# A change to a kernel

A Trainium2 kernel in raw Bass. Each change is traced through the code before it is run; then its result is given, and at the end why.

## The inputs

From the reference program:

~~~python
kernel_name = 'mk_vit_tower_d1_tok_img256_r4_2e78d6'
~~~

The reference program's inputs, by name, type and shape:

~~~text
x: float32 [4, 64, 64, 64]
L0_tok_qkv_w: float32 [192, 64]
L0_tok_qkv_b: float32 [192]
L0_tok_proj_w: float32 [64, 64]
L0_tok_proj_b: float32 [64]
L0_attn_norm_w: float32 [64]
L0_attn_in_proj_w: float32 [256, 64]
L0_attn_conv_w: float32 [128, 1, 4]
L0_attn_conv_b: float32 [128]
L0_attn_A_log: float32 [128, 16]
L0_attn_projB_w: float32 [16, 128]
L0_attn_projC_w: float32 [16, 128]
L0_attn_projDelta_w: float32 [128, 128]
L0_attn_projDelta_b: float32 [128]
L0_attn_D: float32 [128]
L0_attn_out_proj_w: float32 [64, 128]
L0_ffn_router_w1: float32 [64, 32]
L0_ffn_router_b1: float32 [32]
L0_ffn_router_w2: float32 [32, 6]
L0_ffn_router_b2: float32 [6]
L0_ffn_expert_w1: float32 [6, 64, 64]
L0_ffn_expert_b1: float32 [6, 64]
L0_ffn_expert_w2: float32 [6, 64, 64]
L0_ffn_expert_b2: float32 [6, 64]
L0_ffn_expert_w3: float32 [6, 64, 64]
L0_ffn_expert_b3: float32 [6, 64]
~~~

## The kernel

This version passes the check below. Parts that the changes do not touch are left out, as marked.

~~~python
from contextlib import ExitStack
import numpy as np
import concourse.bass as bass
from concourse import mybir
F32 = mybir.dt.float32
F32R = mybir.dt.float32r
BF16 = mybir.dt.bfloat16
ALU = mybir.AluOpType
ACT = mybir.ActivationFunctionType
X_AXIS = mybir.AxisListType.X
B, IMG, C = 4, 64, 64
HEADS, HD, WIN = 8, 8, 8
# ... lines 13 to 21 left out
E, EP, RH = 6, 3, 32
# ... lines 23 to 26 left out
KEPT = [("ident", 128), ("wq", 128), ("wq2", 128), ("wk", 128), ("wk2", 128), ("wv", 128), ("bias_qk", 4),
        ("cos", 64), ("sin", 64), ("wp", 128), ("conv_b", 1), ("delta_b", 1),
        ("wdelta", 128), ("wb", 128), ("wc", 128), ("y_sel", 128),
        ("w_out", 64), ("rw1", 2 * RH), ("rb2", E), ("rev", E),
        ("ew1", 2 * EP * 128), ("eb1", EP), ("ew2", EP * 128), ("eb2", EP), ("ew3", EP * C),
        ("keep", NCH + 1), ("headmask", 8)]
ONCE = [("bv_rep", 128), ("wp_row", 64), ("normw", 1), ("conv_in", 128), ("conv_tap", 256), ("z_in", 128),
        ("d_skip", 1), ("a_log", NU), ("rb1", 1), ("rw2", E)]
APART = [("eb3", NW * C)]
PACKED = KEPT + ONCE + APART
SELECT = [("unit_sel", 8 * 128), ("w_sel", EP * 128)]
def columns(plan):
    at, out = 0, {}
    for name, n in plan:
        out[name] = (at, at + n)
        at += n
    return out, at
COL, N_PACKED = columns(PACKED)
SEL, N_SELECT = columns(SELECT)
N_KEPT = sum(n for _, n in KEPT)
N_ONCE = sum(n for _, n in ONCE)
A_USES = [("xT", 0), ("k", 1), ("q", 0), ("k2", 1), ("q2", 0), ("v0", 0), ("v1", 1)]
A_USES += [(f"S{_w}", _w % 2) for _w in range(NW)] + [("top", 0)]
for _w in range(NW):
    A_USES += [(f"T{_w}", 1 - _w % 2), (f"P{_w}", 1 - _w % 2)]
O_USES = [("oT", 0), ("proj", 0)]
B_USES = [(n, int(n == "z1")) for n in ("n0", "n1", "conv0", "conv1", "z0", "z1", "d0", "d1", "c0", "c1")]
PAIRED = (0, 3, 1, 4, 2, 5)
W_USES = [(f"wb_{_j}", 0) for _j in PAIRED]
G_USES = [(f"{_n}_{_e}", 0) for _e in range(EP) for _n in ("h1", "h2")]
F_USES = [(n, 0) for n in ("mo", "fT", "r", "lg", "h1_0", "h2_0", "h1_1", "h2_1", "h1_2", "h2_2", "wT", "outT", "out")]
LAYERS = ("h1_0", "h2_0", "h1_1", "h2_1", "h1_2", "h2_2")
LAYERS_PE = {15 + _i: _n for _i, _n in enumerate(LAYERS)}
LAYERS_ACT = {16 + _i: _n for _i, _n in enumerate(LAYERS)}
# ... lines 61 to 66 stand in the diff
    def at(self, chunk, k):
        return max(chunk * self.per + k, 0)
class Use:
    def __init__(self, bank, filled, drained, index):
        self.bank, self.index = bank, index
        self.fills, self.drains = filled, drained
        self.filled, self.drained = filled.sem, drained.sem
    def opens(self, chunk):
        return self.drains.at(chunk, self.index)
    def full(self, chunk):
        return self.fills.at(chunk, self.index + 1)
    def empty(self, chunk):
        return self.drains.at(chunk, self.index + 1)
def tower(nc, x, packed, select, out):
    with ExitStack() as ctx:
        def sb(name, shape, dt=F32):
            return ctx.enter_context(nc.sbuf_tensor(name, shape, dt))
        def sem(name):
            return ctx.enter_context(nc.semaphore(name))
        def sig(name, per):
            return Signal(sem(name), per)
        psum = [ctx.enter_context(nc.psum_tensor(f"bank{i}", [128, 512], F32)) for i in range(8)]
        decay_ps, b_ps, y_ps = psum[0:2], psum[2], psum[3]
        def bank_uses(stage, uses, first):
            count = [sum(b == bank for _, b in uses) for bank in range(max(b for _, b in uses) + 1)]
            signals = [(Signal(sem(f"{stage}_filled{b}"), n), Signal(sem(f"{stage}_drained{b}"), n))
                       for b, n in enumerate(count)]
            return {name: Use(psum[first + b], *signals[b], [n for n, x in uses if x == b].index(name))
                    for name, b in uses}
        A = bank_uses("a", A_USES, 4)
        Bk = bank_uses("b", B_USES, 6)
        W = bank_uses("w", W_USES, 6)
        G = bank_uses("g", G_USES, 6)
        F = bank_uses("f", F_USES, 7)
        O = bank_uses("o", O_USES, 7)
# ... lines 102 to 108 stand in the diff
        d_col = sb("d_col", [128, 1])
        a_neg = sb("a_neg", [128, NU])
        h_bias = sb("h_bias", [128, C])
        rw2_2 = sb("rw2_2", [2 * RH, 2 * E])
        rb1_2 = sb("rb1_2", [2 * RH, 1])
        xin = sb("xin", [128, 8, C])
        xT = sb("xT", [128, NW * 64])
        rot = sb("rot", [128, 4, 512])
        q_diag = sb("q_diag", [128, NW, 128])
        k_heads = sb("k_heads", [128, NW, HEADS, 64])
        v_diag = sb("v_diag", [128, NW, 8, 18])
# ... lines 120 to 125 stand in the diff
        att = sb("att", [128, NW, C])
        hid = sb("hid", [128, NW, C])
        cen = sb("cen", [128, NW, C])
        sq = sb("sq", [128, NW, C])
        lnx = cen
        xn = sq
        attT = sq[:, :, :].rearrange("p w c -> p (w c)")
        h_ln = sb("h_ln", [128, 2, NW, C])
        st_a = sb("st_a", [128, 20, NW])
        xnT = sb("xnT", [128, 3 + CH])
        xz = sb("xz", [128, 2, 4, BAND])
        delta, ex_d, ln_d, xdel = (sb(n, [128, CH]) for n in ("delta", "ex_d", "ln_d", "xdel"))
        c_rep = sb("c_rep", [128, CH])
        dl = sb("dl", [128, 4, BAND])
        xd = sb("xd", [128, 8, BAND])
        hs = sb("hs", [128, 4, BAND])
        hc = sb("hc", [128, 8, BAND])
        state = sb("state", [128, NU])
        y_gated = sb("y_gated", [128, NW, 2, 64])
        h1 = sb("h1", [128, NW, C])
        fcen = sb("fcen", [128, NW, C])
        fsq = sb("fsq", [128, NW, C])
        fn = fsq
        st_f = sb("st_f", [128, 20, NW])
# ... lines 150 to 156 stand in the diff
        outT = fT
        e1 = sb("e1", [128, 2, 512])
        wb = e1
        ew = sb("ew", [128, 2 * EP, 512])
        rh = ew[0:2 * RH, 2 * EP - 1, :]
        res = sb("res", [128, NW, C])
        staging = hc[:, 0:2, :].rearrange("p a b -> p (a b)")
        once = hc[:, 3:5, :].rearrange("p a b -> p (a b)")
        def col(name, a=0, b=None):
            lo, hi = COL[name]
            lo2, hi2 = lo + a, hi if b is None else lo + b
            if lo >= N_KEPT:
                return once[:, lo2 - N_KEPT:hi2 - N_KEPT]
            return wts[:, lo2:hi2]
        def rows(name, n, a=0, b=None):
            return col(name, a, b)[0:n]
        loaded, staged, placed, opened = sem("loaded"), sem("staged"), sem("placed"), sem("opened")
        setup_pe, setup_act, setup_dve, setup_pool = sem("setup_pe"), sem("setup_act"), sem("setup_dve"), sem("setup_pool")
        x_in = sig("x_in", 32)
        roped = sig("roped", 2)
        top_ready = sig("top_ready", 1)
        heads_in = sig("heads_in", 12 * 16)
        heads_act = sig("heads_act", HEADS // 2)
        rec_ready = sig("rec_ready", 1)
        att_ready = sig("att_ready", 1)
        ln1_dve = sig("ln1_dve", 2)
        ln1_act = sig("ln1_act", 7)
        ln1_pool = sig("ln1_pool", 15)
        tail_kept = sig("tail_kept", 1)
        silu_ready = sig("silu_ready", 1)
        soft_act = sig("soft_act", 2)
        soft_dve = sig("soft_dve", 1)
# ... lines 189 to 199 left out
        gated = sig("gated", 2)
        skipped = sig("skipped", 2)
# ... lines 202 to 206 left out
        weighed = sig("weighed", 2 * EP)
# ... lines 208 to 213 left out
        def has(k):
            return 0 <= k < NCH
# ... lines 216 to 225 left out
        def _(sp):
# ... lines 227 to 298 left out
            at = SEL["w_sel"][0]
            src = select[0:2 * E, at:at + EP * 128]
            sp.wait_ge(setup_pool, 1)
            sp.dma_start(staging[0:2 * E, 0:EP * 128], src).then_inc(staged, 16)
            dst = staging[2 * E:4 * E, EP * 128:2 * EP * 128].rearrange("p (e h c) -> p e h c", e=EP, h=2)
            src = src.rearrange("p (e h c) -> p e h c", e=EP, h=2)
            for half in range(2):
                sp.dma_start(dst[:, :, half, :], src[:, :, 1 - half, :]).then_inc(staged, 16)
            sp.wait_ge(loaded, 32)
            sp.dma_start(col("z_in")[64:128], packed[0:64, COL["z_in"][0]:COL["z_in"][1]]).then_inc(staged, 16)
            for half in range(2):
                p = slice(RH * half, RH * half + RH)
                sp.dma_start(rb1_2[p, :], packed[0:RH, bias:bias + 1], allow_slow_non_contiguous=True).then_inc(placed, 16)
            sp.wait_ge(setup_dve, 2)
            for half in range(2):
                p = slice(RH * half, RH * half + RH)
                sp.dma_start(rw2_2[p, E * half:E * half + E], packed[0:RH, lo:hi]).then_inc(placed, 16)
                b3 = COL["eb3"][0]
                for part in range(2):
                    at = E * (2 * half + part)
                    sp.dma_start(eb3_2[at:at + E, half, :], packed[0:E, b3:b3 + C]).then_inc(placed, 16)
                p, other = slice(64 * half, 64 * half + 64), slice(64 - 64 * half, 128 - 64 * half)
                lo, hi = COL["ew3"]
                sp.dma_start(ew3_x[p, :], packed[other, lo:hi]).then_inc(placed, 16)
                lo, hi = COL["eb2"]
                sp.dma_start(eb2_x[p, :], packed[other, lo:hi], allow_slow_non_contiguous=True).then_inc(placed, 16)
                lo, hi = COL["rw2"]
            rounds(body)
            sp.wait_ge(stored.sem, stored.at(NCH - 1, 256))
        @block.tensor
        def _(pe):
            ident = col("ident")
            def spread_b(k, q, h):
                if h == 0:
                    pe.wait_ge(silu_ready.sem, silu_ready.at(k, 1))
# ... lines 334 to 339 stand in the diff
                    pe.wait_ge(skipped.sem, skipped.at(k, h + 1))
                for g in range(4):
                    n = 4 * quad + g
                    pe.wait_ge(weighted.sem, weighted.at(k, n + 1))
                    last = pe.matmul(y_ps[32 * g:32 * g + 32, :], col("y_sel", 32 * i, 32 * i + 32), hc[:, n % 8, :],
                                     start=False, stop=True, skip_group_check=True)
                last.then_inc(y_quads.sem, 1)
            def fill(use, k):
                if use.index or past(k - 1):
                    pe.wait_ge(use.drained, use.opens(k))
            def keys_queries(k, names, weights):
                uses = [A[name] for name in names]
                for use in uses:
                    fill(use, k)
                if names[0] == "k":
                    pe.wait_ge(A["xT"].drained, A["xT"].empty(k))
                for crossed, use in enumerate(uses):
                    for half in range(2):
                        p, to = slice(64 * half, 64 * half + 64), 64 * (half ^ crossed)
                        last = pe.matmul(use.bank[to:to + 64, :], col(weights[crossed], 64 * half, 64 * half + 64)[p], xT[p, :],
                                         start=True, stop=True)
                    last.then_inc(use.filled, 1)
            def attend_first(k, s):
                if s == 1:
                    keys_queries(k, ("k", "q"), ("wk", "wq"))
                if s == 3:
                    keys_queries(k, ("k2", "q2"), ("wk2", "wq2"))
                if s == 18:
                    use = A["top"]
                    fill(use, k)
                    pe.wait_ge(A["S7"].drained, A["S7"].empty(k))
                    pe.transpose(use.bank[0:64, 0:128], neg_max[:, :, :], ident).then_inc(use.filled, 1)
# ... lines 372 to 429 left out
            def turned(k, w):
# ... lines 431 to 434 left out
                for hp in range(4):
# ... lines 436 to 438 left out
                    last = pe.matmul(use.bank[:, at], top_sel[:, row:row + 2, :], top_row[:, :],
                                     start=False, stop=True, skip_group_check=True)
# ... lines 441 to 496 left out
            def experts(k, n):
# ... lines 498 to 504 left out
                    last.then_inc(use.filled, 1)
                if n == 12:
                    use = F["fT"]
                    fill(use, k)
                    if has(k + 2):
                        pe.wait_ge(Bk["z1"].drained, Bk["z1"].empty(k + 2))
                    if has(k + 3):
                        pe.wait_ge(O["proj"].drained, O["proj"].empty(k + 3))
                    pe.wait_ge(ln2_pool.sem, ln2_pool.at(k, 7))
                    for i in range(4):
                        last = pe.transpose(use.bank[:, 128 * i:128 * i + 128], fn[:, 2 * i:2 * i + 2, :], ident)
                    last.then_inc(use.filled, 1)
                if n == 13:
                    use = F["r"]
                    fill(use, k)
                    pe.matmul(use.bank[0:2 * RH, :], col("rw1"), fT[:, :], start=True, stop=True).then_inc(use.filled, 1)
                if n == 14:
                    use = F["lg"]
                    fill(use, k)
                    for i in range(4):
                        last = pe.matmul(use.bank[:, 2 * E * i:2 * E * i + 2 * E], rh[:, 128 * i:128 * i + 128],
                                         rw2_2[:, :], start=True, stop=True)
                    last.then_inc(use.filled, 1)
                if n == 22:
                    use = F["wT"]
                    fill(use, k)
                    pe.wait_ge(route_dve.sem, route_dve.at(k, 25))
                    for i in range(4):
                        last = pe.transpose(use.bank[0:4 * E, 128 * i:128 * i + 128],
                                            w_parts[:, 2 * i:2 * i + 2, :, :].bitcast(F32), ident)
                    last.then_inc(use.filled, 1)
                if n == 25:
# ... lines 537 to 543 stand in the diff
                        layer3(k, e)
                if n == SLOTS + 1:
                    use = F["out"]
                    fill(use, k)
                    for i in range(4):
                        last = pe.transpose(use.bank[:, 128 * i:128 * i + 128], outT[:, 128 * i:128 * i + 128], ident)
                    last.then_inc(use.filled, 1)
            def weights(k, n, before, chunk):
                if 23 <= n < 23 + 2 * EP:
                    j = PAIRED[n - 23]
                    use = W[f"wb_{j}"]
                    fill(use, k)
                    if n == 23:
                        pe.wait_ge(before.drained, before.empty(chunk))
                        pe.wait_ge(F["wT"].drained, F["wT"].empty(k))
                    pe.matmul(use.bank[:, :], w_sel[:, j, :], wT[:, :], start=True, stop=True)\
                      .then_inc(use.filled, 1)
            def layers(k, n, before):
                name = LAYERS_PE.get(n)
                if name:
                    what, e = name.split("_")
                    if what == "h1":
                        layer1(k, int(e), before)
                    else:
                        layer2(k, int(e))
            def layer1(k, e, before):
                uses = F[f"h1_{e}"], G[f"h1_{e}"]
                for use in uses:
                    fill(use, k)
                if e == 0 and before:
                    pe.wait_ge(before[0].drained, before[0].empty(before[1]))
                for s, use in enumerate(uses):
                    p, at = slice(64 * s, 64 * s + 64), 128 * (EP * s + e)
                    pe.matmul(use.bank[:, :], col("ew1", at, at + 128)[p], fT[p, :], start=True, stop=True)\
                      .then_inc(use.filled, 1)
            def layer2(k, e):
                uses = F[f"h2_{e}"], G[f"h2_{e}"]
                for use in uses:
                    fill(use, k)
                for s, use in enumerate(uses):
                    for par in range(2):
                        p, to, at = slice(64 * par, 64 * par + 64), 64 * (par ^ s), 128 * e + 64 * par
                        last = pe.matmul(use.bank[to:to + 64, :], col("ew2", at, at + 64)[p], e1[p, s, :],
                                         start=True, stop=True)
                    last.then_inc(use.filled, 1)
            def layer3(k, e):
                use = F["outT"]
                pe.wait_ge(weighed.sem, weighed.at(k, 2 * e + 2))
                for s in range(2):
                    w3 = ew3_x[:, C * e:C * e + C] if s else col("ew3", C * e, C * e + C)
                    last = pe.matmul(use.bank[64 * s:64 * s + 64, :], w3, ew[:, EP * s + e, :],
                                     start=False, stop=True, skip_group_check=True)
                if e == EP - 1:
                    last.then_inc(use.filled, 1)
            def body(c, odd):
                before_layers = ((Bk["d1"], c + 1) if has(c + 1) else (Bk["c1"], c) if has(c) else
                                 (W["wb_5"], c - 2) if has(c - 2) else None)
# ... lines 601 to 606 stand in the diff
                        spread_b(c + 1, 1 - odd, 0)
                    if has(k):
                        attend_first(k, s)
                    if has(c - 2):
                        experts(c - 2, SLOTS + n)
                    if has(c - 1) and n == 1:
                        collect(c - 1, 1 - odd, 7)
                    if has(c) and n % 4 == 1 and n >= 5:
                        collect(c, odd, (n - 5) // 4)
                    if has(c):
                        second(c, odd, n)
                    if has(c - 1):
                        experts(c - 1, n)
                    if has(c + 1):
                        prepare(c + 1, 1 - odd, n)
                    if has(k):
                        attend(k, s)
                    if has(c + 2):
                        project(c + 2, n)
                    if has(c - 1):
                        layers(c - 1, n, before_layers)
                        weights(c - 1, n, *before_weights)
            pe.wait_ge(loaded, 32)
            pe.matmul(y_ps[:, :], ident, wts[:, 0:BAND], start=True, stop=True).then_inc(opened, 1)
# ... lines 631 to 638 stand in the diff
        def _(act):
            def tables(name):
                act.preload_act_table_set(name)
            def copy(out_, in_):
                return act.activation(out_, in_, ACT.Copy)
            def decay(k, n):
                g = group(n)
                act.wait_ge(dl_in[n % 4].sem, dl_in[n % 4].at(k, 16 * (n // 4) + 16))
                if n > 1 or past(k - 1):
                    act.wait_ge(scanned.sem, scanned.at(k, n - 1))
                act.activation(decay_ps[n % 2][:, :], dl[:, n % 4, :], ACT.Exp, scale=a_neg[:, g:g + 1])\
                   .then_inc(decayed.sem, 1)
            def values_out(k, s):
                if s == 18:
                    use = A["top"]
                    act.wait_ge(use.filled, use.full(k))
                    copy(top_row[0:64, :], use.bank[0:64, 0:128]).then_inc(use.drained, 1)
                for w in range(NW):
                    if s == AT["P"][w] + 1:
                        use = A[f"P{w}"]
                        act.wait_ge(use.filled, use.full(k))
                        if w == 0 and past(k - 1):
                            act.wait_ge(att_ready.sem, att_ready.at(k - 1, 1))
                        copy(pv[:, w, :, :], use.bank[:, 0:72].rearrange("p (h c) -> p h c", h=HEADS)).then_inc(use.drained, 1)
                for w in range(NW):
                    if s == AT["T"][w] + 1:
                        use = A[f"T{w}"]
                        act.wait_ge(use.filled, use.full(k))
                        act.activation(probsT[:, w % 2, :], use.bank[:, :], ACT.Exp, scale=SCALE).then_inc(use.drained, 1)
            def attend(k, s):
                if s == 0:
                    use = A["xT"]
                    act.wait_ge(use.filled, use.full(k))
                    copy(xT[:, :].rearrange("p (w i j) -> p w i j", w=NW, i=WIN),
                         use.bank[:, :].rearrange("p (i w j) -> p w i j", w=NW, i=WIN)).then_inc(use.drained, 1)
                for v in range(2):
                    if s == 5 + v:
                        use = A[f"v{v}"]
                        act.wait_ge(use.filled, use.full(k))
                        for half in range(2):
                            p = slice(64 * half, 64 * half + 64)
                            last = copy(v_diag[p, 4 * v:4 * v + 4, :, 9 * half:9 * half + 8],
                                        use.bank[p, 0:256].rearrange("p (w g c) -> p w g c", w=4, g=8))
                        last.then_inc(use.drained, 1)
            def project(k, n):
                if n == 9:
# ... lines 685 to 688 left out
                    copy(attT[:, :], use.bank[:, :]).then_inc(use.drained, 1)
# ... lines 690 to 705 left out
            def prepare(k, q, n):
                for s, i2 in ((2, 0), (3, 1)):
                    if n == s:
# ... lines 709 to 712 left out
                        for par in range(2):
                            for half in range(2):
# ... lines 715 to 718 left out
                                last = copy(dst, src)
                        last.then_inc(use.drained, 1)
                for h in range(2):
# ... lines 722 to 728 left out
                    if n == 6 + h:
                        use = Bk[f"z{h}"]
                        act.wait_ge(use.filled, use.full(k))
                        copy(xz[:, q, 2 + h, :], use.bank[:, :]).then_inc(use.drained, 1)
# ... lines 733 to 759 left out
            def skip(k, q, h):
# ... lines 761 to 764 left out
                act.activation(y_ps[:, :], xz[:, q, h, :], ACT.Identity, scale=d_col[:, :]).then_inc(skipped.sem, 1)
            def rep(k, name, h):
                use = Bk[name]
                act.wait_ge(use.filled, use.full(k))
                if past(k - 1):
                    act.wait_ge(weighted.sem, weighted.at(k - 1, NU * h + NU))
                copy(c_rep[:, BAND * h:BAND * h + BAND], use.bank[:, :]).then_inc(use.drained, 1)
            def experts(k, n):
                if n == 7:
                    act.wait_ge(ln2_pool.sem, ln2_pool.at(k, 2))
                    act.activation(fsq[:, :, :], fcen[:, :, :], ACT.Square, scale=ROOT).then_inc(ln2_act.sem, 1)
                if n == 9:
                    act.wait_ge(ln2_dve.sem, ln2_dve.at(k, 2))
                    inv_root(k, st_f, 2, 0, 3, 4, ln2_act, 2)
                if n == 12:
                    use = F["fT"]
                    act.wait_ge(use.filled, use.full(k))
                    copy(fT[:, :], use.bank[:, :]).then_inc(use.drained, 1)
                if n == 13:
                    use = F["r"]
                    act.wait_ge(use.filled, use.full(k))
                    act.activation(rh[:, :], use.bank[0:2 * RH, :], ACT.Relu, bias=rb1_2[:, :]).then_inc(use.drained, 1)
                if n == 15:
                    act.wait_ge(route_dve.sem, route_dve.at(k, 3))
                    act.activation(rt[:, 2, :, :], rt[:, 1, :, :], ACT.Exp).then_inc(route_act.sem, 1)
                if n == 18:
                    act.wait_ge(route_dve.sem, route_dve.at(k, 14))
                    act.activation(st_f[:, 14, :], st_f[:, 13, :], ACT.Exp).then_inc(route_act.sem, 1)
                if 24 <= n < 24 + 2 * EP:
                    i = n - 24
                    use = W[f"wb_{PAIRED[i]}"]
                    act.wait_ge(use.filled, use.full(k))
                    if i > 1 or past(k - 1):
                        act.wait_ge(weighed.sem, weighed.at(k, i - 1))
                    copy(wb[:, i % 2, :], use.bank[:, :]).then_inc(use.drained, 1)
# ... lines 800 to 806 stand in the diff
                    copy(outT[:, :], use.bank[:, :]).then_inc(use.drained, 1)
            def layers(k, n):
                name = LAYERS_ACT.get(n)
                if name:
                    what, e = name.split("_")
                    e = int(e)
                    for s, use in enumerate((F[name], G[name])):
                        act.wait_ge(use.filled, use.full(k))
                        if what == "h1":
                            act.activation(e1[:, s, :], use.bank[:, :], ACT.Relu, bias=col("eb1", e, e + 1))\
                               .then_inc(use.drained, 1)
                        else:
                            bias = eb2_x[:, e:e + 1] if s else col("eb2", e, e + 1)
                            act.activation(ew[:, EP * s + e, :], use.bank[:, :], ACT.Relu, bias=bias).then_inc(use.drained, 1)
            def heads(k, s):
                if s in (5, 6):
                    for h in (2 * s - 10, 2 * s - 9):
                        if h == 0:
                            act.wait_ge(roped.sem, roped.at(k, 1))
                        act.activation(k_heads[:, :, h, :], rot[:, 1, :].rearrange("p (w j) -> p w j", w=NW), ACT.Copy,
                                       scale=col("headmask", h, h + 1)).then_inc(heads_act.sem, 1)
            def body(c, odd):
                for n in range(SLOTS):
                    k, s = attention_at(c, n)
                    far = ahead(c, n, 2)
                    if far:
                        decay(*far)
                    if has(k):
                        values_out(k, s)
                    if has(c):
                        second(c, odd, n)
                    if has(c - 1):
                        layers(c - 1, n)
                        experts(c - 1, n)
                    if has(c - 2):
                        experts(c - 2, SLOTS + n)
                    if has(k):
                        attend(k, s)
                        heads(k, s)
                    if has(c + 2):
                        project(c + 2, n)
                    if has(c + 1):
                        prepare(c + 1, 1 - odd, n)
                    if has(c + 2):
                        normalize(c + 2, n)
            act.wait_ge(loaded, 32)
            act.activation(a_neg[:, :], col("a_log"), ACT.Exp).then_inc(setup_act, 1)
            act.wait_ge(setup_act, 1)
            act.activation(a_neg[:, :], a_neg[:, :], ACT.Copy, scale=-1.0).then_inc(setup_act, 1)
            act.wait_ge(setup_act, 2)
# ... lines 857 to 864 stand in the diff
            def feed(k, n):
                h = n // NU
                dve.wait_ge(xd_in[n % 8].sem, xd_in[n % 8].at(k, 16 * (n // 8) + 16))
                if n % NU == 0:
                    dve.wait_ge(b_full.sem, b_full.at(k, h + 1))
                dve.tensor_tensor(xd[:, n % 8, :], xd[:, n % 8, :], b_ps[:, :], ALU.mult).then_inc(injected.sem, 1)
            def scan(k, n):
                g = group(n)
                dve.wait_ge(injected.sem, injected.at(k, n + 1))
                dve.wait_ge(decayed.sem, decayed.at(k, n + 1))
                if n > 3 or past(k - 1):
                    dve.wait_ge(weighted.sem, weighted.at(k, n - 3))
                    dve.wait_ge(stated.sem, stated.at(k, n - 3))
                dve.tensor_tensor_scan(hs[:, n % 4, :], decay_ps[n % 2][:, :], xd[:, n % 8, :],
                                       state[:, g:g + 1], ALU.mult, ALU.add).then_inc(scanned.sem, 1)
            def gated_out(k, q, h):
                order = "p (i w j) -> p w i j"
                dve.wait_ge(y_quads.sem, y_quads.at(k, 4 * h + 4))
                if h == 0 and past(k - 1):
                    dve.wait_ge(F["mo"].filled, F["mo"].full(k - 1))
                dve.tensor_tensor(y_gated[:, :, h, :].rearrange("p w (i j) -> p w i j", i=8),
                                  y_ps[:, :].rearrange(order, i=8, w=8),
                                  xz[:, q, 2 + h, :].rearrange(order, i=8, w=8), ALU.mult)\
                   .then_inc(gated.sem, 1)
            def maxima(k, s):
                if s in AT["max"]:
                    w = AT["max"].index(s)
                    use = A[f"S{w}"]
                    dve.wait_ge(use.filled, use.full(k))
                    if w == 0 and past(k - 1):
                        dve.wait_ge(A["top"].filled, A["top"].full(k - 1))
# ... lines 896 to 964 left out
            def route(k, n):
                st, done = st_f, route_dve
                wide = [128, NW, E]
# ... lines 968 to 971 left out
                if n == 15:
                    use = F["lg"]
                    dve.wait_ge(use.filled, use.full(k))
                    dve.tensor_tensor(rt[:, 0, :, :], use.bank[:, 0:NW * E].rearrange("p (w e) -> p w e", w=NW), rb2, ALU.add)\
# ... lines 976 to 1027 left out
                    dve.wait_ge(done.sem, done.at(k, 23))
                    dve.tensor_copy(w_parts[:, :, 0, :], rt[:, 13, :, :]).then_inc(done.sem, 1)
                    dve.wait_ge(done.sem, done.at(k, 24))
                    dve.tensor_tensor(w_parts[:, :, 1, :], rt[:, 13, :, :], w_parts[:, :, 0, :].bitcast(F32),
                                      ALU.subtract).then_inc(done.sem, 1)
            def body(c, odd):
                for n in range(SLOTS):
                    k, s = attention_at(c, n)
                    if has(k):
                        maxima(k, s)
                    if has(c):
                        scan(c, n)
                    for i in {0: (), 1: (1, 2)}.get((n + 2) % NU, (2,)):
                        near = ahead(c, n, i)
                        if near:
                            feed(*near)
                    if has(c - 1) and n == 2:
                        gated_out(c - 1, 1 - odd, 1)
                    if has(c) and n == 19:
                        gated_out(c, odd, 0)
                    if has(c - 2):
                        experts(c - 2, odd, SLOTS + n)
                    if has(c + 1):
                        prepare(c + 1, n)
                    if has(k):
                        attend(k, s)
                    if has(c + 2):
                        normalize(c + 2, n)
                    if has(c - 1):
                        experts(c - 1, 1 - odd, n)
            dve.memset(rw2_2[:, :], 0.0).then_inc(setup_dve, 1)
            dve.memset(eb3_2[:, :, :], 0.0).then_inc(setup_dve, 1)
# ... lines 1060 to 1080 stand in the diff
            def const(i):
                return eps[:, i:i + 1].to_broadcast([128, NW])
            def center(k, src, st, dst, done):
                pool.tensor_tensor(st[:, 1, :], st[:, 0, :], const(4), ALU.mult).then_inc(done.sem, 1)
                pool.wait_ge(done.sem, done.at(k, 1))
                pool.tensor_tensor(dst[:, :, :], src[:, :, :], st[:, 1, :].unsqueeze(2).to_broadcast([128, NW, C]),
                                   ALU.subtract).then_inc(done.sem, 1)
            def refine(k, st, w, r0, tmp, dst, done, first):
                pool.tensor_tensor(st[:, tmp, :], st[:, r0, :], st[:, r0, :], ALU.mult).then_inc(done.sem, 1)
                pool.wait_ge(done.sem, done.at(k, first + 1))
                pool.tensor_tensor(st[:, tmp + 1, :], st[:, tmp, :], st[:, w, :], ALU.mult).then_inc(done.sem, 1)
                pool.wait_ge(done.sem, done.at(k, first + 2))
                pool.tensor_tensor(st[:, tmp, :], st[:, tmp + 1, :], const(5), ALU.add).then_inc(done.sem, 1)
                pool.wait_ge(done.sem, done.at(k, first + 3))
                pool.tensor_tensor(st[:, dst, :], st[:, tmp, :], st[:, r0, :], ALU.mult).then_inc(done.sem, 1)
                pool.wait_ge(done.sem, done.at(k, first + 4))
            def scale(k, src, r, dst, done):
                pool.tensor_tensor(dst[:, :, :], src[:, :, :], r.unsqueeze(2).to_broadcast([128, NW, C]),
                                   ALU.mult).then_inc(done.sem, 1)
            def weigh(k, n):
                h, g = n // NU, group(n)
                pool.wait_ge(scanned.sem, scanned.at(k, n + 1))
                if n % NU == 0:
                    pool.wait_ge(Bk[f"c{h}"].drained, Bk[f"c{h}"].empty(k))
                if n >= 8 or past(k - 1):
                    pool.wait_ge(y_quads.sem, y_quads.at(k, n // 4 - 1))
                pool.tensor_tensor(hc[:, n % 8, :], hs[:, n % 4, :], c_rep[:, BAND * h:BAND * h + BAND], ALU.mult)\
                    .then_inc(weighted.sem, 1)
                if h == 0:
                    pool.tensor_copy(state[:, g:g + 1], hs[:, n % 4, BAND - 1:BAND]).then_inc(stated.sem, 1)
                else:
                    pool.tensor_tensor(state[:, g:g + 1], hs[:, n % 4, BAND - 1:BAND],
# ... lines 1113 to 1151 left out
                        last = pool.tensor_tensor(xdel[:, at], xdel[:, at], ex_d[:, at], ALU.subtract)
                    if step == 1:
                        pool.wait_ge(soft_act.sem, soft_act.at(k, 2))
                        last = pool.tensor_tensor(ln_d[:, at], ln_d[:, at], xdel[:, at], ALU.subtract)
                    if step == 2:
                        last = pool.tensor_tensor(delta[:, at], delta[:, at], ln_d[:, at], ALU.add)
                    if step == 3:
                        last = pool.tensor_tensor(xdel[:, at], delta[:, at], xz[:, q, h, :], ALU.mult)
                    last.then_inc(soft_pool.sem, 1)
            def experts(k, n):
                if n == 6:
                    pool.wait_ge(ln2_dve.sem, ln2_dve.at(k, 1))
                    center(k, h1, st_f, fcen, ln2_pool)
                if n == 11:
                    pool.wait_ge(ln2_act.sem, ln2_act.at(k, 4))
                    refine(k, st_f, 3, 5, 7, 6, ln2_pool, 2)
                    scale(k, fcen, st_f[:, 6, :], fn, ln2_pool)
                if 25 <= n < 25 + 2 * EP:
                    i = n - 25
                    j = PAIRED[i]
                    pool.wait_ge(W[f"wb_{j}"].drained, W[f"wb_{j}"].empty(k))
                    pool.tensor_tensor(ew[:, j, :], ew[:, j, :], wb[:, i % 2, :], ALU.mult).then_inc(weighed.sem, 1)
            def body(c, odd):
                for n in range(SLOTS):
                    k, s = attention_at(c, n)
                    if has(c):
                        weigh(c, n)
                    if has(c - 1):
                        experts(c - 1, n)
                    if has(k):
                        attend(k, s)
                    if has(c + 2):
# ... lines 1184 to 1204 stand in the diff
    s = np.zeros((128, N_SELECT), np.float32)
    def put(name, a, row=0, at=0):
        lo = COL[name][0] + at
        w[row:row + a.shape[0], lo:lo + a.shape[1]] = a
    eye = np.eye(128, dtype=np.float32)
    put("ident", eye)
    swap = [i + 1 - 2 * (i % 2) for i in range(C)]
    qkv, qb = v["L0_tok_qkv_w"], v["L0_tok_qkv_b"]
    parts = [qkv[0:C], qkv[0:C][swap], qkv[C:2 * C], qkv[C:2 * C][swap]]
    biases = [qb[0:C], qb[0:C][swap], qb[C:2 * C], qb[C:2 * C][swap]]
    for half in range(2):
        at = 64 * half
        for n, name in enumerate(("wq", "wq2", "wk", "wk2")):
            put(name, parts[n].T, at, at)
            put("bias_qk", biases[n][:, None], at, n)
        for h in range(HEADS):
            wv = qkv[2 * C + HD * h:2 * C + HD * h + HD].T
            put("wv", wv, at, 64 * (h % 2) + 32 * half + 8 * (h // 2))
        put("wp", v["L0_tok_proj_w"].T, at, at)
    pos = np.arange(WIN, dtype=np.float32)
    freq = (1.0 / 10000.0 ** (np.arange(0, HD // 2, 2, dtype=np.float32) / (HD // 2))).astype(np.float32)
    for ch in range(128):
        c = ch % HD
        ang = pos * freq[(c % 4) // 2]
        ang = np.repeat(ang, WIN) if c < 4 else np.tile(ang, WIN)
        w[ch, COL["cos"][0]:COL["cos"][1]] = np.cos(ang)
        w[ch, COL["sin"][0]:COL["sin"][1]] = np.sin(ang) if c % 2 else -np.sin(ang)
        w[ch, COL["headmask"][0] + (ch % 64) // HD] = 1.0
    put("bv_rep", np.broadcast_to(qb[2 * C:][:, None], (C, 128)))
    put("bv_rep", np.ones((1, 128), np.float32), C)
    put("wp_row", v["L0_tok_proj_w"].T)
    put("wp_row", v["L0_tok_proj_b"][None], C)
    inw, cw = v["L0_attn_in_proj_w"], v["L0_attn_conv_w"]
    for half in range(2):
# ... lines 1239 to 1263 left out
    put("rb2", np.broadcast_to(v["L0_ffn_router_b2"][None], (128, E)))
    put("rev", np.broadcast_to(np.arange(E, 0, -1, dtype=np.float32)[None], (128, E)))
    for e in range(E):
        p, o = e // 2, 64 * (e % 2)
        for k in range(2):
            put("ew1", v["L0_ffn_expert_w1"][e], 64 * k, 128 * (EP * k + p) + o)
# ... lines 1270 to 1273 left out
        for t in range(NW):
            put("eb3", v["L0_ffn_expert_b3"][e][None], E * t + e, C * t)
        for part in range(2):
            at = SEL["w_sel"][0] + 128 * p + o
            s[E * part + e, at:at + 64] = 1.0
# ... lines 1279 to 1294 left out
~~~

## The check

Each version is built for the chip and then run in the instruction-level simulator with its race detector on. The run must end, and the outputs must be finite and agree with the reference within bounds. A version can fail by a data race, a semaphore race, a deadlock, NaN or inf, wrong values, a read of memory that it has not written, or a refusal by the build. The simulator fills memory that was never written with NaN and refuses most reads of bytes that still belong to an earlier tile.

## Change 1, to the kernel above

~~~diff
--- before.py
+++ after.py
@@ -61,6 +61,7 @@
 SLOTS = 2 * NU
 AT = {"S": [9, 11, 13, 15], "max": [10 + _w for _w in range(NW)],
       "T": [19, 20, 22, 23, 25, 26, 28, 29], "P": [21, 21, 24, 24, 27, 27, 30, 30]}
+FILLERS = {7: 4, 8: 5, 11: 5, 16: 1, 23: 6, 24: 1, 25: 1, 26: 5, 27: 2, 30: 1}
 class Signal:
     def __init__(self, sem, per):
         self.sem, self.per = sem, per
@@ -102,7 +103,7 @@
         delta_dram = nc.dram_tensor("delta_rows", (NCH * DI, CH), F32).ap()
         xdel_dram = nc.dram_tensor("xdel_rows", (NCH * DI, CH), F32).ap()
         wts = sb("wts", [128, N_KEPT])
-        w_sel = sb("w_sel", [4 * E, 2 * EP, 128], F32R)
+        w_sel = sb("w_sel", [128, 2 * EP, 128], F32R)
         eps = sb("eps", [128, 6])
         conv_w = sb("conv_w", [128, 2, 128])
         z_w = sb("z_w", [128, 128])
@@ -120,6 +121,7 @@
         neg_max = sb("neg_max", [128, NW, HEADS])
         top_row = sb("top_row", [128, 128], BF16)
         top_sel = sb("top_sel", [128, NW * HEADS, 64], BF16)
+        zeros = sb("zeros", [128, 128], BF16)
         probsT = sb("probsT", [128, 2, 512])
         pv = sb("pv", [128, NW, HEADS, HD + 1])
         rec = sb("rec", [128, NW, HEADS])
@@ -150,7 +152,7 @@
         rt = sb("rt", [128, 14, NW, E])
         w_parts = sb("w_parts", [128, NW, 2, E], F32R)
         fT = sb("fT", [128, 512])
-        wT = sb("wT", [4 * E, 512], F32R)
+        wT = sb("wT", [128, 512], F32R)
         eb3_2 = sb("eb3_2", [4 * E, 2, C])
         ew3_x = sb("ew3_x", [128, EP * C])
         eb2_x = sb("eb2_x", [128, EP])
@@ -334,6 +336,9 @@
                 if h or past(k - 1):
                     pe.wait_ge(injected.sem, injected.at(k, NU * h))
                 pe.matmul(b_ps[:, :], col("wb"), xz[:, q, h, :], start=True, stop=True).then_inc(b_full.sem, 1)
+            def keep_busy(n):
+                for _ in range(FILLERS.get(n, 0)):
+                    pe.matmul(y_ps[:, :], zeros[:, :], top_sel[:, 0:8, :], start=False, stop=True, skip_group_check=True)
             def collect(k, q, quad):
                 h, i = quad // 4, quad % 4
                 if i == 0:
@@ -537,7 +542,7 @@
                     use = F["outT"]
                     fill(use, k)
                     for s in range(2):
-                        pe.matmul(use.bank[64 * s:64 * s + 64, :], eb3_2[:, s, :], wT[:, :].bitcast(F32),
+                        pe.matmul(use.bank[64 * s:64 * s + 64, :], eb3_2[:, s, :], wT[0:4 * E, :].bitcast(F32),
                                   start=True, stop=True)
                 for e, slot in enumerate((27, 29, 31)):
                     if n == slot:
@@ -601,6 +606,8 @@
                 before_weights = (Bk["c0"], c + 1) if has(c + 1) else (G["h2_2"], c - 1)
                 for n in range(SLOTS):
                     k, s = attention_at(c, n)
+                    if has(c):
+                        keep_busy(n)
                     if has(c) and n == 14:
                         spread_b(c, odd, 1)
                     if has(c + 1) and n == 30:
@@ -631,8 +638,8 @@
             pe.matmul(b_ps[:, 0:C], rows("bv_rep", 65), rows("wp_row", 65), start=True, stop=True)\
               .then_inc(setup_pe, 1)
             pe.wait_ge(placed, 192)
-            pe.wait_ge(setup_dve, 10)
-            pe.wait_ge(setup_pool, 14)
+            pe.wait_ge(setup_dve, 11)
+            pe.wait_ge(setup_pool, 15)
             pe.wait_ge(setup_act, 3)
             rounds(body)
         @block.scalar
@@ -800,7 +807,7 @@
                 if n == 22:
                     use = F["wT"]
                     act.wait_ge(use.filled, use.full(k))
-                    copy(wT[:, :], use.bank[0:4 * E, :]).then_inc(use.drained, 1)
+                    copy(wT[0:4 * E, :], use.bank[0:4 * E, :]).then_inc(use.drained, 1)
                 if n == SLOTS:
                     use = F["outT"]
                     act.wait_ge(use.filled, use.full(k))
@@ -857,8 +864,8 @@
             copy(top_sel[:, :, :], col("ident", 0, 64).unsqueeze(2).to_broadcast([128, 64, 64])).then_inc(setup_act, 1)
             tables("natural_log_exp_and_others")
             act.wait_ge(placed, 192)
-            act.wait_ge(setup_pool, 14)
-            act.wait_ge(setup_dve, 10)
+            act.wait_ge(setup_pool, 15)
+            act.wait_ge(setup_dve, 11)
             rounds(body)
         @block.vector
         def _(dve):
@@ -1060,21 +1067,22 @@
             dve.memset(xnT[:, :], 0.0).then_inc(setup_dve, 1)
             dve.wait_ge(loaded, 32)
             dve.wait_ge(staged, 64)
-            dve.tensor_copy(w_sel[:, :, :], staging[0:4 * E, 0:2 * EP * 128].rearrange("p (a b) -> p a b", a=2 * EP))\
+            dve.tensor_copy(w_sel[:, :, :], staging[:, 0:2 * EP * 128].rearrange("p (a b) -> p a b", a=2 * EP))\
                .then_inc(setup_dve, 1)
+            dve.memset(wT[:, :].bitcast(F32), 0.0).then_inc(setup_dve, 1)
             dve.tensor_copy(d_col[:, :], col("d_skip")).then_inc(setup_dve, 1)
             dve.tensor_scalar(conv_w[:, 0, :], col("conv_in"), col("normw"), None, ALU.mult).then_inc(setup_dve, 1)
             dve.tensor_scalar(z_w[:, :], col("z_in"), col("normw"), None, ALU.mult).then_inc(setup_dve, 1)
-            dve.wait_ge(setup_dve, 6)
+            dve.wait_ge(setup_dve, 7)
             dve.tensor_tensor(conv_w[:, 1, :], conv_w[:, 0, :], col("conv_tap", 128, 256), ALU.mult)\
                .then_inc(setup_dve, 1)
-            dve.wait_ge(setup_dve, 8)
+            dve.wait_ge(setup_dve, 9)
             dve.tensor_tensor(conv_w[:, 0, :], conv_w[:, 0, :], col("conv_tap", 0, 128), ALU.mult)\
                .then_inc(setup_dve, 1)
             dve.wait_ge(setup_pe, 1)
             dve.tensor_copy(h_bias[:, :], b_ps[:, 0:C]).then_inc(setup_dve, 1)
-            dve.wait_ge(setup_dve, 10)
-            dve.wait_ge(setup_pool, 14)
+            dve.wait_ge(setup_dve, 11)
+            dve.wait_ge(setup_pool, 15)
             rounds(body)
         @block.gpsimd
         def _(pool):
@@ -1184,21 +1192,22 @@
                         normalize(c + 2, n)
                     if has(c + 1):
                         prepare(c + 1, 1 - odd, n)
-            pool.memset(staging[0:4 * E, :], 0.0).then_inc(setup_pool, 1)
+            pool.memset(staging[:, :], 0.0).then_inc(setup_pool, 1)
             pool.memset(q_diag[:, :, :], 0.0).then_inc(setup_pool, 1)
             pool.memset(top_row[:, :], 0.0).then_inc(setup_pool, 1)
+            pool.memset(zeros[:, :], 0.0).then_inc(setup_pool, 1)
             pool.memset(v_diag[:, :, :, :], 0.0).then_inc(setup_pool, 1)
             pool.memset(k_heads[:, :, :, :], 0.0).then_inc(setup_pool, 1)
             for half in range(2):
-                pool.wait_ge(setup_pool, 4 + half)
+                pool.wait_ge(setup_pool, 5 + half)
                 pool.memset(v_diag[64 * half:64 * half + 64, :, :, 9 * half + 8:9 * half + 9], 1.0)\
                     .then_inc(setup_pool, 1)
-            pool.wait_ge(setup_pool, 7)
+            pool.wait_ge(setup_pool, 8)
             pool.memset(state[:, :], 0.0).then_inc(setup_pool, 1)
             for i, v in enumerate((LN_EPS, RMS_EPS, -0.5 * LN_EPS, -0.5 * RMS_EPS, 1.0 / C, 1.5)):
                 pool.memset(eps[:, i:i + 1], v).then_inc(setup_pool, 1)
-            pool.wait_ge(setup_pool, 14)
-            pool.wait_ge(setup_dve, 10)
+            pool.wait_ge(setup_pool, 15)
+            pool.wait_ge(setup_dve, 11)
             rounds(body)
 def pack(v):
     w = np.zeros((128, N_PACKED), np.float32)
~~~

### Trace

1. The diff, hunk by hunk.
- `FILLERS`: a table of slot to count, ten slots from 7 to 30, 31 fillers a chunk.
- `w_sel` grows from 24 to 128 partitions (F32R, [128, 6, 128]).
- New `zeros` [128, 128] BF16.
- `wT` grows from 24 to 128 partitions (F32R, [128, 512]).
- `keep_busy`: matmuls into `y_ps` (bank 3), reading `zeros` and `top_sel[:, 0:8, :]`, without a semaphore.
- The eb3 matmul and the ACT copy are narrowed to `wT[0:4 * E, :]`.
- `body` of PE: `if has(c): keep_busy(n)` at the head of each slot.
- `setup_dve` constants 10 to 11 and `setup_pool` 14 to 15 on PE, ACT, DVE and Pool.
- DVE: the `w_sel` copy reads all 128 partitions of `staging`; new memset of `wT` through `bitcast(F32)`; inner waits move up by one.
- Pool: the `staging` memset covers 128 partitions; new memset of `zeros`; inner waits move up.

2. `setup_dve` recounted. rw2_2 1, eb3_2 2, xnT 3, w_sel 4, wT memset 5, d_col 6, conv_w[0] 7, z_w 8. `wait_ge(setup_dve, 7)` stands before the read of conv_w[0], which is number 7. conv_w[1] is 9; `wait_ge(setup_dve, 9)` precedes the overwrite of conv_w[0] that conv_w[1] read. The overwrite is 10, h_bias is 11. The final waits of 11 on four engines match. SP's `wait_ge(setup_dve, 2)` covers rw2_2 and eb3_2, which are still first. The count is reachable and complete.

3. `setup_pool` recounted. staging 1, q_diag 2, top_row 3, zeros 4, v_diag 5, k_heads 6. The loop waits 5, then 6: v_diag's memset is number 5, so half 0 starts after it. Its increments give 7 and 8; `wait_ge(setup_pool, 8)` is met. state 9, six eps memsets 10 to 15. Final waits of 15 match. SP's `wait_ge(setup_pool, 1)` still stands for the staging memset, the first Pool instruction.

4. Who writes staging rows 24 to 127 before DVE reads them? `pool.memset(staging[:, :], 0.0)` does, over 1024 columns; DVE reads 768. SP waits for 1, then issues three staging DMAs and one for z_in, each +16, which gives 64. DVE waits for `staged` 64. So the memset comes before the DMAs and the DMAs before the copy. Is the wider memset over other live data? `staging` is `hc[:, 0:2, :]`, `once` is `hc[:, 3:5, :]`; planes 0-1 and 3-4 are disjoint. ONCE's columns come to 713 plus NU; `SLOTS = 2 * NU` with quads of four units up to 7 gives NU 16, so 729, inside 1024. Pool's first `weigh` overwrites hc only after `wait_ge(setup_dve, 11)`, past the w_sel copy. Lines 227 to 298 are left out and might stage more; the total of 64 is already filled by the printed DMAs, so no other DMA need be counted by it.

5. `wT` rows 24 to 127: written by the DVE memset (number 5), zero for ever, since ACT writes only rows 0 to 23. ACT and PE enter the rounds after setup_dve 11, so the memset cannot race the first copy. The weights matmul now contracts over 128 rows: rows 24 and up are 0 times 0, since w_sel's copy is zero there. The eb3 matmul keeps K = 24: `eb3_2` has 24 partitions and the operand is `wT[0:4 * E, :]`. Both shapes agree.

6. Is the memset of an F32R tile through F32 legal? VectorE writes SBUF in a 4-byte dtype, and zero has the same bits in either format. Whether the builder demands that every producer of an fp32r matmul operand writes in F32R is something the Trainium skill does not say. The passing code writes every printed fp32r operand in F32R (ACT's copy, the `w_sel` copy), so it gives no precedent for an F32 writer. This remains a build risk, with no printed line deciding it.

7. The filler's operands. `zeros[:, :]` is K = 128, M = 128, BF16; `top_sel` is [128, 64, 64] BF16, so `0:8` gives 8 * 64 = 512 moving columns. The output is 128 by 512 FP32, one bank, within the matmul limit. Both inputs are BF16. `zeros` is written by Pool number 4, behind PE's wait of 15. `top_sel` is written whole by ACT from ident columns 0:64 as the third setup_act increment, and PE waits for 3. Its values are 0 and 1, so each product is exactly 0 and no NaN arises.

8. Does adding zero preserve `y_ps`? The filler has `start=False`. The Trainium skill's PSUM page says that such a matmul adds where the bit is set and that ACT writes change no bits. The opening `pe.matmul(y_ps[:, :], ident, wts[:, 0:BAND], start=True, ...)` sets the bits of the bank on all four quadrants, and later printed matmuls into the bank use `start=False`. So the bits stay set and the sum stays the same.

9. Can a filler meet ACT's `skip` write or DVE's `gated_out` read in bank 3? Collects in chunk c: slot 5 quad 0, 9 quad 1, 13 quad 2, 17 quad 3, 21 quad 4, 25 quad 5, 29 quad 6, and quad 7 in slot 1 of the next trip. Quads 0 and 4 have i == 0 and wait for `skipped` h + 1.
 Fillers in slots 7, 8, 11, 16 therefore follow the wait for `skipped` 1 in slot 5 and precede quad 3 in slot 17. DVE's read for h = 0 needs `y_quads` 4, incremented by quad 3's last matmul. The TensorE page says that matmuls complete in program order, so the fillers are done by then.

10. Second half: slots 23, 24, 25, 26, 27, 30 follow quad 4 in slot 21, which waits for `skipped` 2. For h = 1, DVE waits for `y_quads` 8, raised by quad 7 in slot 1 of the next trip, after the slot 30 filler. No filler falls in slots 17 to 22 or 0 to 6, the windows where ACT and DVE own the bank. Within a slot `keep_busy` comes first, but slots 5, 17, 21 have no entry, and slot 25 lies inside the owned window. A middle chunk repeats this with offset counts.

11. What orders ACT's skip for h = 1 after DVE's read is in lines 761 to 764, left out. It matters as before: ACT must already wait for the earlier read, and the read waits for quad 3, which the earlier fillers precede. For the last chunk, c = NCH - 1 still has fillers to slot 30, and quad 7 follows at c = NCH through `has(c - 1)`. For c < 0 or c = NCH, `has(c)` is false, so there are no strays.

12. Deadlock and neighbours: fillers hold no waits or increments, so no cycle is added. The collect tiles use 32-column groups with K = 128, so no row tiles differ between a filler and a collect. Space: w_sel and wT already reserved their bytes on every partition, as allocation reserves all 128; only `zeros` adds 256 bytes.

13. Weighing: the riskiest access is the filler write to `y_ps`. It is closed by `pe.wait_ge(skipped.sem, skipped.at(k, h + 1))` in slots 5 and 21 and by the `y_quads` increments of slots 17 and 1. Counts agree and every new byte is written before it is read. What remains is a possible build objection to the F32 memset of an fp32r operand. The forecast is a pass.

Verdict before the run: it passes the check (chance of passing: 80 in 100).

### Result

The version passed the check. It also gave the right result on a Trainium2 chip.

## Why change 1 passed

A near version failed with a data race:

~~~text
PsumBankConflict: PSUM bank conflict (core 0): Activation WRITE(bank3) and the earlier PE WRITE(bank3) both use PSUM bank 3, partitions 0-31, and nothing orders them: the earlier instruction is PE instruction #649 and engine Activation is only synchronized with PE instructions through #644.
Prior Instruction I-3587 :  PE Matmult out=[dt.float32@bank3_set:[[512, 128], [1, 512]]] in=[dt.bfloat16@top_sel_set:[[4096, 128], [1, 512]], dt.bfloat16@zeros_set:[[128, 128], [1, 128]]] start_tensor_calc=False stop_tensor_calc=True tile_size=(128, 128) tile_position=(0, 0) 
[cut]
~~~

From that version to this one:

~~~diff
--- before.py
+++ after.py
@@ -62,5 +62,5 @@
 AT = {"S": [9, 11, 13, 15], "max": [10 + _w for _w in range(NW)],
       "T": [19, 20, 22, 23, 25, 26, 28, 29], "P": [21, 21, 24, 24, 27, 27, 30, 30]}
-FILLERS = {7: 4, 8: 5, 11: 5, 16: 1, 21: 1, 23: 5, 24: 1, 25: 1, 26: 5, 27: 2, 30: 1}
+FILLERS = {7: 4, 8: 5, 11: 5, 16: 1, 23: 6, 24: 1, 25: 1, 26: 5, 27: 2, 30: 1}
 class Signal:
     def __init__(self, sem, per):
~~~

The riskiest point is the filler's write to `y_ps` (bank 3), which ACT also writes in `skip` and DVE reads in `gated_out`. The fillers carry no semaphore, so only their slot keeps them in order.

In slots 5 and 21 `collect` waits `pe.wait_ge(skipped.sem, skipped.at(k, h + 1))`. Fillers in 7, 8, 11 and 16 follow the first wait and precede quad 3 in slot 17; those from 23 to 30 follow the second and precede quad 7 in slot 1 of the next trip. The increments of `y_quads` by those quads come from later matmuls on the same queue, and the Trainium skill's TensorE page says matmuls complete in program order.

The near version had `21: 1`. `keep_busy(n)` stands at the head of the slot, before `collect`, so that filler ran after quad 3 had signalled and before the wait for the second `skipped`. The message names it: a PE matmul reading `top_sel` and `zeros` and writing bank 3, PE instruction #649, with Activation synchronized only through #644. Moving that one filler to slot 23 puts it behind the wait.

Rule: two engines on one bank and quadrant must be ordered (PSUM page and message). The data survive because the fillers' zero products are added wherever the bit is set, and the opening matmul set the bits of the whole bank.

The trace in hindsight. The forecast was right. Steps 9 and 10 decided it: they found the windows in which ACT and DVE own the bank, and step 10 names 17 to 22 as free of fillers, which covers the near version's slot 21.

Step 10 draws the windows of ACT and DVE too wide: in PE's order they run from quad 3 in slot 17 to the wait in slot 21, and from quad 7 in slot 1 to the wait in slot 5. The "owned window" that it gives slot 25 is PE's.

Step 11 rested on the left-out start of `skip`; the pass settles that this order holds in the simulator. Step 4's NU of 16 was inferred from the printed quads, and it noted that lines 227 to 298 are not shown. Step 6's doubt about a memset of `wT` through `bitcast(F32)` is settled: the build accepted it, and the chip gave the right result.

To carry over. When matmuls without semaphores are added to a PSUM bank that other engines also use, place each one between PE's wait for the other engine's write and the later matmul that signals the next reader, checking its position inside the slot as well.
